# A change to a kernel

A Trainium2 kernel in raw Bass. Each change is traced through the code before it is run; then its result is given, and at the end why.

## The inputs

From the reference program:

~~~python
kernel_name = 'mk_conv_preact_d4_conv_nchw48_r2_64373b'
~~~

The reference program's inputs, by name, type and shape:

~~~text
x: float32 [4, 48, 128, 128]
L0_conv_qkv_w: float32 [144, 48, 1, 1]
L0_conv_dw_w: float32 [144, 1, 3, 3]
L0_conv_proj_w: float32 [48, 48, 1, 1]
L0_conv_temperature: float32 [1, 1, 1]
L1_conv_down_w: float32 [48, 48, 5]
L1_conv_down_b: float32 [48]
L1_conv_right_w: float32 [48, 48, 5]
L1_conv_right_b: float32 [48]
L1_conv_left_w: float32 [48, 48, 5]
L1_conv_left_b: float32 [48]
L2_conv_down_w: float32 [48, 48, 5]
L2_conv_down_b: float32 [48]
L2_conv_right_w: float32 [48, 48, 5]
L2_conv_right_b: float32 [48]
L2_conv_left_w: float32 [48, 48, 5]
L2_conv_left_b: float32 [48]
L3_conv_W1: float32 [48, 16]
L3_conv_b1: float32 [16]
L3_conv_gamma: float32 [8]
L3_conv_beta: float32 [8]
L3_conv_dw_w: float32 [8, 1, 3, 3]
L3_conv_dw_b: float32 [8]
L3_conv_pw_w: float32 [8, 8, 1, 1]
L3_conv_pw_b: float32 [8]
L3_conv_W2: float32 [8, 48]
L3_conv_b2: float32 [48]
~~~

## The kernel

This version passes the check below. Parts that the changes do not touch are left out, as marked.

~~~python
from contextlib import ExitStack
import concourse.bass as bass
from concourse import mybir
ALU = mybir.AluOpType
ACT = mybir.ActivationFunctionType
AX = mybir.AxisListType.X
F32 = mybir.dt.float32
ds = bass.ds
NB, C, H, W = 4, 48, 128, 128
HALF = 64
P = HALF + C
LO, HI = slice(0, C), slice(HALF, P)
K2, J2 = H // 2, W // 2
SUB = K2 * J2
IMG = 2 * SUB
COLS = NB * IMG
BN = 512
NSTAT = IMG // BN
GN_EPS = 1e-5
NORM_FLOOR_SQ = 1e-24
IN_ROWS = 16
IN_COLS = IN_ROWS * W
LOADS = H // IN_ROWS
BLK = 8
NBLK = K2 // BLK
ZSUB = (BLK + 2) * J2
PAIRS = 4 * NBLK
QK = 2 * C
STEPS = H - 1
PASSES = 4
CHUNK = 2048
NCH = COLS // CHUNK
TOK = 48
HID = 16
G = HID // 2
TCOLS = H * W * C // 128
TPAIRS = TCOLS // (2 * TOK)
GROUPS = TPAIRS // 4
GW = W + 2
WQ = 16
NQ = W // WQ
LN_EPS = 1e-5
TWO = 2
X_STATS = 1 + NB * LOADS
SLOTS = (0, 2, 5, 8, 11, 14)
N_CONST = 17 + 2 * G
N_SCAN_DMA = 2 + 6 * 10
N_BAND = G * 3 * 5
ATT_LINKS = 8
MLP_LINKS = 12
class Chain:
    def __init__(self, eng, sem):
        self.eng, self.sem, self.links, self.turn = eng, sem, 0, None
    def enter(self, turn, rate):
        self.turn, self.rate, self.first = turn, rate, self.links
    def leave(self, turns):
        assert self.links == self.first + self.rate, (self.links - self.first, self.rate)
        self.links, self.turn = self.first + turns * self.rate, None
    def link(self, ins):
        ins.then_inc(self.sem, 1)
        self.links += 1
        self.eng.wait_ge(self.sem, self.links if self.turn is None else self.turn * self.rate + self.links)
def build(nc, x, qkv_t, v_w, dw_t, dw_v, proj_t, temp, scan_w, scan_b,
          w1, b1, gamma, beta, gdw, gdw_b, gpw_t, gpw_b, w2, b2,
          ident_c, group_half_c, group_flat_c, saved, flat, out):
    with ExitStack() as ctx:
        def sb(name, shape):
            return ctx.enter_context(nc.sbuf_tensor(name, shape, F32))
        def sem(name):
            return ctx.enter_context(nc.semaphore(name))
# ... lines 71 to 90 left out
        def cut(at, dims, parts=128):
            n = 1
            for m in dims:
                n *= m
            v = work[0:parts, at:at + n]
            if len(dims) == 2:
                v = v.rearrange("p (a b) -> p a b", a=dims[0])
            elif len(dims) == 3:
                v = v.rearrange("p (a b c) -> p a b c", a=dims[0], b=dims[1])
            return v
# ... lines 101 to 130 left out
        toks = image[:, 0:NB * TCOLS].rearrange("p (b n) -> p b n", b=NB)
        xn = image[:, NB * TCOLS:NB * TCOLS + TCOLS]
        hid = image[:, COLS - 2048:COLS]
        x_t = [cut(i * 512, [512]) for i in range(2)]
# ... lines 135 to 143 left out
        dev, dev2, n_t, g_t, chm, spm = (cut(at + i * 1024, [1024]) for i in range(6))
        at += 6 * 1024
        s1, s2, s3, s4, s5 = (cut(at + i * 128, [128]) for i in range(5))
# ... lines 147 to 149 left out
        gam_sb, bet_sb, dwb_sb, pwb_sb, pwr_sb = (gates[:, 72 + 8 * i:80 + 8 * i] for i in range(5))
        band_tmp = [sb(f"band_tmp{i}", [128, 128])[:, :] for i in range(2)]
        w2r_sb = sb("w2r_sb", [128, TOK])
        b2_sb = sb("b2_sb", [128, TOK])
        bank = [ctx.enter_context(nc.psum_tensor(f"bank{i}", [128, 512], F32)) for i in range(8)]
# ... lines 155 to 158 left out
        s_gate_zero = sem("s_gate_zero")
# ... lines 160 to 194 left out
        s_xn = sem("s_xn")
        s_xt_p = sem("s_xt_p")
        s_xt_a = sem("s_xt_a")
        s_xt_v = sem("s_xt_v")
        s_hid = sem("s_hid")
        s_gelu = sem("s_gelu")
        s_ln = sem("s_ln")
        s_ln_a = sem("s_ln_a")
        s_gt_p = sem("s_gt_p")
        s_gt_a = sem("s_gt_a")
        s_gate = sem("s_gate")
        s_proj = sem("s_proj")
        s_add = sem("s_add")
        s_res3 = sem("s_res3")
        s_b2 = sem("s_b2")
        s_out = sem("s_out")
        block = ctx.enter_context(nc.Block())
        def own_wait(eng, semaphore, value):
            value = eng.compute_val(value)
            eng.wait_ge(s_gap, 2)
            eng.wait_ge(semaphore, value)
        SCANS = [(True, False, 0, False), (False, False, 0, True), (True, True, 1, False), (False, True, 2, False)]
        def line(g, along_w, at):
            b = slice(2 * g, 2 * g + 2)
            return image5[:, b, at % 2, :, at // 2] if along_w else image5[:, b, at % 2, at // 2, :]
        def step_at(forward, n):
            return (n, n + 1) if forward else (STEPS - n, STEPS - 1 - n)
        TAPS = [(LO, 0, 0, 1), (LO, 1, 0, 0), (HI, 0, 0, 2), (HI, 1, 0, 1), (LO, 1, 1, 2), (HI, 0, 1, 0)]
        def conv_rows(sub):
            return [(0, 1, -1), (1, 0, 0), (2, 1, 0)] if sub == 0 else [(0, 0, 0), (1, 1, 0), (2, 0, 1)]
        @block.sync
        def _(sp):
            rows = x.rearrange("b c h w -> b c (h w)")
            sp.wait_ge(s_gap, 2)
            with sp.Fori(0, NB) as b:
                with sp.Fori(0, LOADS // 2) as q:
                    for m in range(2):
                        sp.wait_ge(s_split, b * LOADS + q * 2 + m + 1)
                        src = rows[ds(b, 1), :, ds(q * 2 * IN_COLS + m * IN_COLS, IN_COLS)]
                        sp.dma_start(rows_in[m][LO, :], src.rearrange("b c n -> (b c) n")).then_inc(s_load[m], 16)
                        src = rows[ds(b, 1), :, ds(q * 2 * IN_COLS + m * IN_COLS + 1, IN_COLS - 1)]
                        sp.dma_start(rows_in[m][HI, 0:IN_COLS - 1],
                                     src.rearrange("b c n -> (b c) n")).then_inc(s_load[m], 16)
            for b in range(NB):
                sp.wait_ge(s_x1, TWO + (b + 1) * 2 * NBLK)
                sp.dma_start(saved[0][:, b * IMG:(b + 1) * IMG],
                             image[0:P, b * IMG:(b + 1) * IMG]).then_inc(s_save, 16)
            sp.wait_ge(s_save, 16 * NB)
            with sp.Fori(0, NCH // 2) as t:
                for m in range(2):
                    sp.wait_ge(s_res, 2 * t + m + 1)
                    sp.dma_start(kept[m], saved[0][:, ds(t * 2 * CHUNK + m * CHUNK, CHUNK)]).then_inc(s_back[m], 16)
            sp.wait_ge(s_res, TWO + NCH)
            for b in range(NB):
                sp.dma_start(saved[1][:, b * IMG:(b + 1) * IMG],
                             image[0:P, b * IMG:(b + 1) * IMG]).then_inc(s_save, 16)
            sp.wait_ge(s_save, 32 * NB)
            kept_rows = saved[1].rearrange("p (b s n) -> p b s n", b=NB, s=2)
            with sp.Fori(0, NB // 2) as bp:
                with sp.Fori(0, NBLK // 2) as q:
                    for m in range(2):
                        sp.wait_ge(s_res, bp * NBLK + 2 * q + (NCH + m + 1))
                        src = kept_rows[:, ds(2 * bp, 2), :, ds(q * 2 * BN + m * BN, BN)]
                        sp.dma_start(kept[m].rearrange("p (a n) -> p a n", a=4),
                                     src.rearrange("p b s n -> p (b s) n")).then_inc(s_back[m], 16)
            for m in range(2):
                sp.wait_ge(s_flat[m], 32 + 32 * NCH // 2)
            for b in range(NB):
                sp.dma_start(toks[:, b, :], flat[b].rearrange("(p n) -> p n", p=128)).then_inc(s_tok[b], 16)
            grid = flat.rearrange("b (c h w) -> b h c w", c=C, h=H)
            grid_out = out.rearrange("b c h w -> b h c w")
            for b in range(NB):
                sp.wait_ge(s_xn, b + 1)
                dst = toks[:, b, :].rearrange("p (c w) -> p c w", c=C)
                sp.dma_start(dst, grid[b]).then_inc(s_res3, 16)
                sp.wait_ge(s_add, TWO + (b + 1) * 2 * NQ)
                sp.dma_start(grid_out[b], dst).then_inc(s_out, 16)
            sp.wait_ge(s_out, 16 * NB)
        @block.gpsimd
        def _(pool):
            pool_chain = Chain(pool, s_pool)
            def ms(v, value):
                pool_chain.link(nc.gpsimd.memset(v, value))
# ... lines 278 to 280 left out
            for m in range(2):
                nc.gpsimd.memset(rows_in[m][32:HALF, :], 0.0).then_inc(s_gap, 1)
            pool.wait_ge(s_gap, 2)
            for m in range(2):
                ms(blk_n[m], 0.0)
                nc.gpsimd.memset(blk_z[m], 0.0).then_inc(s_border, 1)
                pool.wait_ge(s_border, m + 1)
            ms(ones, 1.0)
            ms(zero_row, 0.0)
# ... lines 290 to 292 left out
            ms(out_w[0], 0.0)
            nc.gpsimd.memset(out_w[1], 0.0).then_inc(s_zero, 1)
            pool.wait_ge(s_zero, 1)
            ms(scan_bias[:, :], 0.0)
            nc.gpsimd.memset(scan_wt[:, :, :, :], 0.0).then_inc(s_scan_w, 1)
            pool.wait_ge(s_scan_w, 1)
            pool.wait_ge(s_split, TWO + NB * LOADS)
            pool.wait_ge(s_const, 16 * N_CONST)
            n = 0
            for c in range(G):
                for dx in range(3):
                    for dy in range(3):
                        tap = gdw_sb[:, c * 9 + dy * 3 + dx:c * 9 + dy * 3 + dx + 1]
                        if dy:
                            pool.wait_ge(s_band, n)
                            ins = nc.gpsimd.tensor_scalar(band_tmp[dy - 1], identp[:, dy:dy + 128], tap, None, ALU.mult)
                            ins.then_inc(s_band, 1)
                            pool.wait_ge(s_band, n + 1)
                            nc.gpsimd.tensor_tensor(band[:, c * 3 + dx, :], band[:, c * 3 + dx, :], band_tmp[dy - 1],
                                                    ALU.add).then_inc(s_band, 1)
                            n += 2
                        else:
                            nc.gpsimd.tensor_scalar(band[:, c * 3 + dx, :], identp[:, 0:128], tap, None,
                                                    ALU.mult).then_inc(s_band, 1)
                            n += 1
            assert n == N_BAND
            pool.wait_ge(s_flat[0], 32 + 32 * NCH // 2)
            pool.wait_ge(s_flat[1], 32 + 32 * NCH // 2)
            ms(w1_sb, 0.0)
            ms(n_pad, 0.0)
            for m in range(2):
                nc.gpsimd.memset(x_t[m][96:128, :], 1.0).then_inc(s_gate_zero, 1)
            pool.wait_ge(s_gate_zero, 2)
            pool.dma_start(w1_sb[0:TOK, 0:HID], w1).then_inc(s_gate_const, 16)
            pool.dma_start(w1_sb[TOK:2 * TOK, HID:2 * HID], w1).then_inc(s_gate_const, 16)
            pool.dma_start(w1_sb[96:97, 0:HID], b1).then_inc(s_gate_const, 16)
            pool.dma_start(w1_sb[96:97, HID:2 * HID], b1).then_inc(s_gate_const, 16)
            pool.wait_ge(s_band, N_BAND)
            nc.gpsimd.tensor_copy(s1[:, 0:WQ], ident[:, 0:WQ]).then_inc(s_band, 1)
            n = N_BAND + 1
            for c in range(1, G):
                pool.wait_ge(s_band, n)
                nc.gpsimd.tensor_tensor(s1[:, 0:WQ], s1[:, 0:WQ], ident[:, c * WQ:(c + 1) * WQ],
                                        ALU.add).then_inc(s_band, 1)
                n += 1
            pool.wait_ge(s_band, n)
            for o in range(G):
                nc.gpsimd.tensor_scalar(pw_k[:, o, :], s1[:, 0:WQ], pwr_sb[:, o:o + 1], None, ALU.mult)
            for e in range(TOK):
                last = nc.gpsimd.tensor_scalar(w2_k[:, e, :], s1[:, 0:WQ], w2r_sb[:, e:e + 1], None, ALU.mult)
            last.then_inc(s_band, 1)
            with pool.Fori(0, NB) as b:
                pool.wait_ge(s_res3, 16 * b + 16)
                v = toks[:, ds(b, 1), :].rearrange("p b (c w) -> p (b c) w", c=C)
                nc.gpsimd.tensor_tensor(v, v, b2_sb[:, :].unsqueeze(2).to_broadcast([128, C, W]),
                                        ALU.add).then_inc(s_b2, 1)
        @block.scalar
        def _(act):
            consts = [(identp[:, :], ident_c), (group_half[:, :], group_half_c), (group_flat[:, :], group_flat_c),
                      (qkv_sb[LO, :], qkv_t), (qkv_sb[HI, :], qkv_t),
                      (dw_sb[LO].rearrange("p a b -> p (a b)"), dw_t.partition_broadcast(C)),
                      (dw_sb[HI].rearrange("p a b -> p (a b)"), dw_t.partition_broadcast(C)),
# ... lines 355 to 362 left out
            for dst, src in consts:
                act.dma_start(dst, src).then_inc(s_const, 16)
            def split(c):
                m, b, k0 = c % 2, c // LOADS, c % LOADS * BLK
                act.wait_ge(s_load[m], 32 * (c // 2 + 1))
                src = rows_in[m].rearrange("p (k s j q) -> p s k j q", k=BLK, s=2, j=J2)[:, :, :, :, 0]
                nc.scalar.copy(image5[:, b, :, k0:k0 + BLK, :], src).then_inc(s_split, 1)
            for c in range(LOADS):
                split(c)
            def deviation(r, c0=0, c1=NB):
                act.wait_ge(s_gn_v, 3 * r + 3)
                nc.scalar.activation(gn_std[:, c0:c1], gn_var[:, c0:c1], ACT.Sqrt).then_inc(s_gn_std, 1)
# ... lines 375 to 394 left out
            def norms(b):
                act.wait_ge(s_sm_v, 5 * b + 1)
                nc.scalar.activation(col[:, 2:3], col[:, 1:2], ACT.Sqrt).then_inc(s_sm_a, 1)
            def exponentials(b):
                act.wait_ge(s_sm_v, 5 * b + 3)
                nc.scalar.activation(probs, logits, ACT.Exp, bias=col[0:C, 5:6],
                                     accum_out=col[0:C, 6:7]).then_inc(s_sm_a, 1)
# ... lines 402 to 441 left out
            for n in range(NBLK):
                act.wait_ge(s_conv, (NB - 1 if n < 2 else NB) * 2 * NBLK + 2 * n - 2)
                stage(NB - 1, n, n % 2)
            act.wait_ge(s_scan_w, 1)
# ... lines 446 to 458 left out
            def normalise(layer):
                act.wait_ge(s_gn, layer + 3)
                act.wait_ge(s_save, (layer + 1) * 16 * NB)
                for b in (2, 3):
                    v = image[0:P, b * IMG:(b + 1) * IMG]
                    last = nc.scalar.activation(v, v, ACT.Identity, bias=gn_shift[0:P, b:b + 1],
                                                scale=gn_scale[0:P, b:b + 1])
                last.then_inc(s_state[1], 1)
            def exchange(along_w, i, n):
                def part(rows, s):
                    v = image5[rows, :, s, :, ds(i, 1)] if along_w else image5[rows, :, s, ds(i, 1), :]
                    return v.rearrange("p b k j -> p b (k j)")
                own_wait(act, s_swap, n + 1)
                nc.scalar.copy(swap_tmp[HI], part(LO, 1)).then_inc(s_swap, 1)
                own_wait(act, s_swap, n + 2)
                nc.scalar.copy(part(LO, 1), part(HI, 0)).then_inc(s_swap, 1)
                own_wait(act, s_swap, n + 3)
                nc.scalar.copy(part(HI, 0), swap_tmp[HI]).then_inc(s_swap, 1)
            for layer in range(2):
                deviation(layer + 2)
# ... lines 479 to 501 left out
            with act.Fori(0, NB // 2) as bp:
                with act.Fori(0, NBLK // 2) as q:
                    for m in range(2):
                        act.wait_ge(s_res, bp * NBLK + 2 * q + (TWO + NCH + m + 1))
                        for i, part in enumerate((LO, HI)):
                            dst = rows[ds(2 * bp + i, 1), :, ds(q * 2 * CHUNK + m * CHUNK, CHUNK)]
                            act.dma_start(dst.rearrange("b c n -> (b c) n"), nat[m][part, :]).then_inc(s_flat[m], 16)
            deviation(4)
            with act.Fori(0, NB) as b:
                for g in range(0, GROUPS, 2):
                    act.wait_ge(s_xt_p, b * GROUPS + g + 1)
                    nc.scalar.copy(x_t[0][0:96, :], bank[0][0:96, :]).then_inc(s_xt_a, 1)
                for i in range(4):
                    act.wait_ge(s_hid, b * GROUPS + 4 * (i + 1))
                    nc.scalar.activation(hid[:, i * 512:(i + 1) * 512], bank[2 + i][:, :], ACT.Gelu).then_inc(s_gelu, 1)
                act.wait_ge(s_gelu, b * 5 + 4)
                nc.scalar.activation(hid, hid, ACT.Gelu).then_inc(s_gelu, 1)
                act.wait_ge(s_ln, b * 2 + 1)
                nc.scalar.activation(s4, s3, ACT.Sqrt).then_inc(s_ln_a, 1)
                act.wait_ge(s_ln, b * 2 + 2)
                act.wait_ge(s_gate_zero, 2)
                nc.scalar.copy(n_pad[:, :, 1:1 + W].rearrange("p c (q w) -> p q c w", q=NQ),
                               spm.rearrange("p (q c w) -> p q c w", q=NQ, c=G)).then_inc(s_ln_a, 1)
                for first, dst in ((1, n_t), (7, g_t)):
                    for i in range(2):
                        act.wait_ge(s_gt_p, b * 8 + first + i)
                        nc.scalar.copy(dst[:, i * 512:(i + 1) * 512], bank[i][:, :]).then_inc(s_gt_a, 1)
        @block.tensor
        def _(pe):
            mm = nc.tensor.matmul
            def group_sums(r, parts, groups, c0=0, c1=NB):
                pe.wait_ge(s_gn_v, 3 * r + 1)
                mm(bank_gn[0:parts, c0:c1], groups, mean_var[0:parts, c0:c1, 0], start=True, stop=True).then_inc(s_gn_mm, 1)
                pe.wait_ge(s_gn_v, 3 * r + 2)
                mm(bank_gn[0:parts, NB + c0:NB + c1], groups, gn_sq[0:parts, c0:c1], start=True, stop=True).then_inc(s_gn_mm, 1)
            pe.wait_ge(s_const, 16 * N_CONST)
            group_sums(0, P, group_half[:, :], 0, 1)
            pe.wait_ge(s_wts, 1)
            def query_keys(stages, pairs, slots, gram_free):
# ... lines 541 to 554 left out
                def gram_pair(i):
                    pe.wait_ge(s_qk_sb, pairs + (i + 1 + TWO))
                    if i == 0:
                        gram_free()
                    for c in range(4):
                        v = qk_sb[i % 2][:, c * QK:(c + 1) * QK]
                        last = mm(bank_gram[0:QK, 0:QK], v, v, start=(i == 0 and c == 0),
                                  stop=(i == PAIRS - 1 and c == 3))
                    last.then_inc(s_gram, 1)
# ... lines 564 to 570 left out
            def key_norms(b):
                own_wait(pe, s_sm_v, 5 * b + 2)
                mm(bank_small[0:C, 0:C], ones, gram_d[:, C:QK], start=True, stop=True).then_inc(s_sm_t, 1)
            def mixing(b):
                own_wait(pe, s_sm_v, 5 * b + 4)
                mm(bank_small[0:C, 64:64 + C], probs_n, proj_sb, start=True, stop=True).then_inc(s_sm_t, 1)
            def tap_weights(b):
                pe.wait_ge(s_sm_v, 5 * b + 5)
                for t in range(9):
                    last = mm(bank_wt[0:P, t * C:(t + 1) * C], v_taps[:, t, :], mix_t, start=True, stop=True)
                last.then_inc(s_sm_t, 1)
# ... lines 582 to 605 left out
            def step(layer, done, scan, n):
                forward, along_w, kind, _ = SCANS[scan]
                at, _ = step_at(forward, n)
                wt = scan_wt[:, 3 * layer + kind]
                for g in range(2):
                    pe.wait_ge(s_state[g], done + (layer * (PASSES * STEPS + 1) + 1))
                    src = line(g, along_w, at)
                    dst = bank[g][0:P, 0:2 * J2].rearrange("p (b j) -> p b j", b=2)
                    mm(dst, wt[:, 1], src, start=True, stop=False)
                    mm(dst[:, :, 1:J2], wt[:, 0], src[:, :, 0:J2 - 1], start=False, stop=False)
                    mm(dst[:, :, 0:J2 - 1], wt[:, 2], src[:, :, 1:J2], start=False, stop=True).then_inc(s_prod[g], 1)
            for layer in range(2):
                group_sums(layer + 2, P, group_half[:, :])
# ... lines 619 to 622 left out
                        pe.wait_ge(s_swap, (2 * layer + 1) * 3 * K2 + 1)
                    for n in range(STEPS):
                        step(layer, scan * STEPS + n, scan, n)
            group_sums(4, 128, group_flat[:, :])
            pe.wait_ge(s_gate_const, 16 * 4)
            pe.wait_ge(s_band, N_BAND + G + 1)
            with pe.Fori(0, NB) as b:
                def turn_tokens(g):
                    if g >= 2:
                        pe.wait_ge((s_xt_a, s_xt_v)[g % 2], b * (GROUPS // 2) + g // 2)
                    for t in range(4):
                        o = (4 * g + t) * 2 * TOK
                        last = nc.tensor.transpose(bank[g % 2][0:2 * TOK, t * 128:(t + 1) * 128],
                                                   xn[:, o:o + 2 * TOK], ident)
                    last.then_inc(s_xt_p, 1)
                def hidden(g):
                    pe.wait_ge((s_xt_a, s_xt_v)[g % 2], b * (GROUPS // 2) + g // 2 + 1)
                    for t in range(4):
                        o = (g % 4 * 4 + t) * 2 * HID
                        last = mm(bank[2 + g // 4][:, o:o + 2 * HID], x_t[g % 2][0:97, t * 128:(t + 1) * 128],
                                  w1_sb, start=True, stop=True)
                    last.then_inc(s_hid, 1)
                pe.wait_ge(s_xn, b + 1)
                turn_tokens(0)
                pe.wait_ge(s_add, b * 2 * NQ + TWO)
                for g in range(1, GROUPS + 1):
                    if g < GROUPS:
                        turn_tokens(g)
                    hidden(g - 1)
                pe.wait_ge(s_ln, b * 2 + 2)
                for q in range(NQ):
                    last = nc.tensor.transpose(bank[q // 4][:, q % 4 * 128:(q % 4 + 1) * 128],
                                               spm[:, q * 128:(q + 1) * 128], ident)
                    if q % 4 == 3:
                        last.then_inc(s_gt_p, 1)
                pe.wait_ge(s_ln_a, b * 2 + 2)
                for c in range(G):
                    for dx in range(3):
                        last = mm(bank[6 + c // 4][:, c % 4 * 128:(c % 4 + 1) * 128], band[:, c * 3 + dx, :],
                                  n_pad[:, c, dx:dx + W], start=(dx == 0), stop=(dx == 2))
                    if c % 4 == 3:
                        last.then_inc(s_gt_p, 1)
                for q in range(NQ):
                    if q % 4 == 0:
                        pe.wait_ge(s_gt_a, b * 4 + q // 4 + 1)
                    last = mm(bank[2 + q // 4][:, q % 4 * 128:(q % 4 + 1) * 128], n_t[:, q * 128:(q + 1) * 128],
                              pw_k.rearrange("p a b -> p (a b)"), start=True, stop=True)
                    if q % 4 == 3:
                        last.then_inc(s_gt_p, 1)
                pe.wait_ge(s_gate, b + 1)
                for q in range(NQ):
                    last = nc.tensor.transpose(bank[q // 4][:, q % 4 * 128:(q % 4 + 1) * 128],
                                               chm[:, q * 128:(q + 1) * 128], ident)
                    if q % 4 == 3:
                        last.then_inc(s_gt_p, 1)
                for q in range(NQ):
                    if q % 4 == 0:
                        pe.wait_ge(s_gt_a, b * 4 + q // 4 + 3)
                    for f in range(2):
                        pe.wait_ge(s_add, b * 2 * NQ + 2 * q + f + 1)
                        mm(bank[4 + f][:, 0:TOK // 2 * WQ], g_t[:, q * 128:(q + 1) * 128],
                           w2_k[:, f * TOK // 2:(f + 1) * TOK // 2, :].rearrange("p a b -> p (a b)"),
                           start=True, stop=True).then_inc(s_proj, 1)
        @block.vector
        def _(dve):
            chain = Chain(dve, s_dve)
            link = chain.link
            v = nc.vector
            stat6 = stats[:, :].rearrange("p (b n) -> p b n", b=NB)
            def take_stats(parts, b, c, src):
                dst = stat6[0:parts, ds(b, 1), ds(c * 6, 6)].rearrange("p b n -> p (b n)")
                return v.bn_stats(dst, src)
            def group_norm(r, parts, n_stat, c0=0, c1=NB):
# ... lines 696 to 702 left out
                link(v.tensor_tensor(gn_sq[p, c], gn_off[p, c], gn_off[p, c], ALU.mult))
                v.tensor_tensor(gn_sq[p, c], gn_sq[p, c], mean_var[p, c, 1], ALU.add).then_inc(s_gn_v, 1)
                dve.wait_ge(s_gn_mm, 2 * r + 2)
                v.tensor_scalar(gn_var[p, c], bank_gn[p, NB + c0:NB + c1], GN_EPS, None, ALU.add).then_inc(s_gn_v, 1)
                dve.wait_ge(s_gn_std, r + 1)
                link(v.reciprocal(gn_scale[p, c], gn_std[p, c]))
                v.scalar_tensor_tensor(out=gn_shift[p, c], in0=gn_mean[p, c], scalar=-1.0, in1=gn_scale[p, c],
                                       op0=ALU.mult, op1=ALU.mult).then_inc(s_gn, 1)
                dve.wait_ge(s_gn, r + 1)
            v.memset(gn_std[:, :], 1.0)
# ... lines 713 to 723 left out
            def x_stats(c):
                dve.wait_ge(s_split, c + 1 + TWO)
                for s in range(2):
                    at = c // LOADS * IMG + s * SUB + c % LOADS * BN
                    last = take_stats(P, c // LOADS, c % LOADS * 2 + s, image[0:P, at:at + BN])
                last.then_inc(s_stat, 1)
# ... lines 730 to 733 left out
            def take_pair(pairs, i):
                dve.wait_ge(s_qk, pairs + (i + 1 + 4))
                dve.wait_ge(s_gram, pairs + (i + 1))
                v.tensor_copy(qk_sb[i % 2], bank[i % 2][:, 0:4 * QK]).then_inc(s_qk_sb, 1)
            def softmax_step(b, t):
                if t == 0:
                    dve.wait_ge(s_gram, b * PAIRS + (PAIRS + TWO))
                    link(v.tensor_copy(gram, bank_gram[0:QK, 0:QK]))
                    link(v.tensor_tensor(gram_d, gram, ident[0:QK, 0:QK], ALU.mult))
                    link(v.tensor_reduce(col[:, 0:1], gram_d, AX, ALU.add))
                    v.tensor_scalar(col[:, 1:2], col[:, 0:1], NORM_FLOOR_SQ, None, ALU.max).then_inc(s_sm_v, 1)
                elif t == 1:
                    dve.wait_ge(s_sm_a, 2 * b + 1)
                    link(v.reciprocal(col[:, 3:4], col[:, 2:3]))
                    v.tensor_scalar(gram_d, ident[0:QK, 0:QK], col[:, 3:4], None, ALU.mult).then_inc(s_sm_v, 1)
                elif t == 2:
                    dve.wait_ge(s_sm_t, 3 * b + 1)
# ... lines 751 to 753 left out
                    link(v.tensor_reduce(col[0:C, 4:5], logits, AX, ALU.max))
                    v.tensor_scalar(col[0:C, 5:6], col[0:C, 4:5], -1.0, None, ALU.mult).then_inc(s_sm_v, 1)
                elif t == 3:
                    dve.wait_ge(s_sm_a, 2 * b + 2)
# ... lines 758 to 768 left out
            def add_block(b, n, staged):
                for sub in range(2):
                    dve.wait_ge(s_conv, b * 2 * NBLK + 2 * n + (2 * NBLK + sub + 1))
                    if staged is not None:
                        dve.wait_ge(s_stage, staged)
                    dst = image5[:, ds(b, 1), sub, ds(n * BLK, BLK), :].rearrange("p b k j -> p (b k j)")
                    v.tensor_tensor(dst, dst, bank_out[sub][0:P, :], ALU.add).then_inc(s_x1, 1)
                    dve.wait_ge(s_x1, b * 2 * NBLK + 2 * n + (sub + 1 + TWO))
                    last = take_stats(P, b, 2 * n + sub, dst)
                return last
# ... lines 779 to 800 left out
            def step(layer, done, scan, n):
                forward, along_w, kind, ahead = SCANS[scan]
                _, at = step_at(forward, n)
                src = (at - 1) % H if ahead else at
                for g in range(2):
                    dve.wait_ge(s_prod[g], done + (layer * PASSES * STEPS + 1))
                    prod = bank[g][0:P, 0:2 * J2].rearrange("p (b j) -> p b j", b=2)
                    v.scalar_tensor_tensor(out=line(g, along_w, at), in0=prod,
                                           scalar=scan_bias[:, 3 * layer + kind:3 * layer + kind + 1],
                                           in1=line(g, along_w, src), op0=ALU.add, op1=ALU.add).then_inc(s_state[g], 1)
            for layer in range(2):
                n_res = layer * NCH
# ... lines 813 to 825 left out
                if layer == 0:
                    with dve.Fori(0, NCH // 4) as t:
                        for m in range(4):
                            dve.wait_ge(s_back[m % 2], t * 32 + (m // 2 + 1) * 16)
                            dst = image[0:P, ds(t * 4 * CHUNK + m * CHUNK, CHUNK)]
                            v.tensor_tensor(dst, dst, kept[m % 2], ALU.add).then_inc(s_res, 1)
                            dve.wait_ge(s_res, 4 * t + (m + 1 + TWO))
                            for c in range(4):
                                src = image[0:P, ds(t * 4 * CHUNK + (m * CHUNK + c * BN), BN)]
# ... lines 835 to 860 left out
            x1 = hid.rearrange("p (w f) -> p w f", f=HID)[:, :, 0:G]
            x2 = hid.rearrange("p (w f) -> p w f", f=HID)[:, :, G:HID]
            dev_v = dev.rearrange("p (w f) -> p w f", f=G)
            dev2_v = dev2.rearrange("p (w f) -> p w f", f=G)
            chm_v = chm.rearrange("p (q c w) -> p q c w", q=NQ, c=G)
            spm_v = spm.rearrange("p (q c w) -> p q c w", q=NQ, c=G)
            with dve.Fori(0, NB) as b:
                chain.enter(b, MLP_LINKS)
                v.tensor_scalar(xn, toks[:, ds(b, 1), :].rearrange("p b n -> p (b n)"), gn_scale[:, ds(b, 1)],
                                gn_shift[:, ds(b, 1)], ALU.mult, ALU.add).then_inc(s_xn, 1)
                for g in range(1, GROUPS, 2):
                    dve.wait_ge(s_xt_p, b * GROUPS + g + 1)
                    if g == 1:
                        dve.wait_ge(s_gate_zero, 2)
                    v.tensor_copy(x_t[1][0:96, :], bank[1][0:96, :]).then_inc(s_xt_v, 1)
                dve.wait_ge(s_gelu, 5 * b + 5)
                link(v.tensor_reduce(s1, x2, AX, ALU.add))
                link(v.scalar_tensor_tensor(out=dev_v, in0=s1.unsqueeze(2).to_broadcast(per_w), scalar=-1.0 / G,
                                            in1=x2, op0=ALU.mult, op1=ALU.add))
                link(v.tensor_tensor(dev2, dev, dev, ALU.mult))
                link(v.tensor_reduce(s2, dev2_v, AX, ALU.add))
                v.tensor_scalar(s3, s2, 1.0 / G, LN_EPS, ALU.mult, ALU.add).then_inc(s_ln, 1)
                dve.wait_ge(s_ln_a, 2 * b + 1)
                link(v.reciprocal(s5, s4))
                link(v.tensor_tensor(dev2_v, dev_v, s5.unsqueeze(2).to_broadcast(per_w), ALU.mult))
                link(v.tensor_tensor(dev2_v, dev2_v, gam_sb.unsqueeze(1).to_broadcast(per_w), ALU.mult))
                v.tensor_tensor(spm_v.rearrange("p q c w -> p q w c"),
                                dev2.rearrange("p (q w f) -> p q w f", q=NQ, f=G),
                                bet_sb.unsqueeze(1).unsqueeze(1).to_broadcast([128, NQ, WQ, G]),
                                ALU.add).then_inc(s_ln, 1)
                dve.wait_ge(s_gt_p, 8 * b + 6)
                for i in range(2):
                    q4 = [128, 4, G, WQ]
                    link(v.tensor_tensor(chm_v[:, 4 * i:4 * i + 4],
                                         bank[2 + i][:, :].rearrange("p (q c w) -> p q c w", q=4, c=G),
                                         pwb_sb.unsqueeze(1).unsqueeze(3).to_broadcast(q4), ALU.add))
                    c4 = [128, NQ, 4, WQ]
                    link(v.tensor_tensor(spm_v[:, :, 4 * i:4 * i + 4, :],
                                         bank[6 + i][:, :].rearrange("p (c q w) -> p q c w", c=4, q=NQ),
                                         dwb_sb[:, 4 * i:4 * i + 4].unsqueeze(1).unsqueeze(3).to_broadcast(c4),
                                         ALU.add))
                link(v.tensor_tensor(chm, chm, spm, ALU.mult))
                v.tensor_tensor(chm_v, chm_v, x1.rearrange("p (q w) c -> p q c w", q=NQ), ALU.mult)\
                    .then_inc(s_gate, 1)
                dve.wait_ge(s_b2, b + 1)
                for q in range(NQ):
                    for f in range(2):
                        dve.wait_ge(s_proj, b * 2 * NQ + 2 * q + f + 1)
                        dst = toks[:, ds(b, 1), :].rearrange("p b (c w) -> p (b c) w", c=C)
                        dst = dst[:, f * TOK // 2:(f + 1) * TOK // 2, q * WQ:(q + 1) * WQ]
                        v.tensor_tensor(dst, dst, bank[4 + f][:, 0:TOK // 2 * WQ].rearrange("p (c w) -> p c w", w=WQ),
                                        ALU.add).then_inc(s_add, 1)
                chain.leave(NB)
def kernel(**inputs):
    import numpy as np
    import concourse.bacc as bacc
    from concourse.bass_utils import run_bass_kernel_spmd as run
    nc = bacc.Bacc("TRN2", target_bir_lowering=False, num_devices=1)
    a = {k: np.asarray(t) for k, t in inputs.items()}
    half = np.concatenate([np.arange(C) // 3, np.full(HALF - C, -1), np.arange(C) // 3])
    flat_group = np.arange(128) // 8
    scans = [a[f"L{n}_conv_{d}_w"] for n in (1, 2) for d in ("down", "right", "left")]
    biases = [a[f"L{n}_conv_{d}_b"] for n in (1, 2) for d in ("down", "right", "left")]
    dw = a["L0_conv_dw_w"].reshape(3 * C, 9)
    arrays = {
        "x": a["x"],
        "qkv_t": a["L0_conv_qkv_w"].reshape(3 * C, C).T,
        "v_w": a["L0_conv_qkv_w"].reshape(3 * C, C)[2 * C:],
        "dw_t": dw.T.reshape(-1),
        "dw_v": dw[2 * C:],
        "proj_t": a["L0_conv_proj_w"].reshape(C, C).T,
        "temp": a["L0_conv_temperature"].reshape(1),
        "scan_w": np.stack([w.transpose(1, 2, 0) for w in scans]),
        "scan_b": np.stack(biases, axis=1),
        "w1": a["L3_conv_W1"], "b1": a["L3_conv_b1"].reshape(1, HID),
        "gamma": a["L3_conv_gamma"], "beta": a["L3_conv_beta"],
        "gdw": a["L3_conv_dw_w"].reshape(-1), "gdw_b": a["L3_conv_dw_b"],
        "gpw_t": a["L3_conv_pw_w"].reshape(G, G).T, "gpw_b": a["L3_conv_pw_b"],
        "w2": a["L3_conv_W2"], "b2": a["L3_conv_b2"],
        "ident_c": np.eye(128, 130, 1, dtype=np.float32),
        "group_half_c": ((half[:, None] == half[None]) & (half[:, None] >= 0)).astype(np.float32) / np.float32(6),
        "group_flat_c": (flat_group[:, None] == flat_group[None]).astype(np.float32) / np.float32(8),
    }
    arrays = {k: np.ascontiguousarray(t) for k, t in arrays.items()}
    aps = {k: nc.dram_tensor(f"in_{k}", t.shape, F32, kind="ExternalInput").ap() for k, t in arrays.items()}
    saved = [nc.dram_tensor(f"saved{i}", (P, COLS), F32).ap() for i in range(2)]
    flat = nc.dram_tensor("flat_rows", (NB, C * H * W), F32).ap()
    out = nc.dram_tensor("out_0", (NB, C, H, W), F32, kind="ExternalOutput").ap()
    build(nc, saved=saved, flat=flat, out=out, **aps)
    r = run(nc, [{f"in_{k}": t for k, t in arrays.items()}], core_ids=[0])
    return r.results[0]["out_0"]
~~~

## The check

Each version is built for the chip and then run in the instruction-level simulator with its race detector on. The run must end, and the outputs must be finite and agree with the reference within bounds. A version can fail by a data race, a semaphore race, a deadlock, NaN or inf, wrong values, a read of memory that it has not written, or a refusal by the build. The simulator fills memory that was never written with NaN and refuses most reads of bytes that still belong to an earlier tile.

## Change 1, to the kernel above

~~~diff
--- before.py
+++ after.py
@@ -47,7 +47,8 @@
 N_SCAN_DMA = 2 + 6 * 10
 N_BAND = G * 3 * 5
 ATT_LINKS = 8
-MLP_LINKS = 12
+MLP_LINKS = 10
+EARLY = 10
 class Chain:
     def __init__(self, eng, sem):
         self.eng, self.sem, self.links, self.turn = eng, sem, 0, None
@@ -202,6 +203,7 @@
         s_ln_a = sem("s_ln_a")
         s_gt_p = sem("s_gt_p")
         s_gt_a = sem("s_gt_a")
+        s_pw_used = sem("s_pw_used")
         s_gate = sem("s_gate")
         s_proj = sem("s_proj")
         s_add = sem("s_add")
@@ -263,12 +265,16 @@
                 sp.dma_start(toks[:, b, :], flat[b].rearrange("(p n) -> p n", p=128)).then_inc(s_tok[b], 16)
             grid = flat.rearrange("b (c h w) -> b h c w", c=C, h=H)
             grid_out = out.rearrange("b c h w -> b h c w")
+            def residual(b):
+                sp.wait_ge(s_xn, b + 1)
+                sp.dma_start(toks[:, b, :].rearrange("p (c w) -> p c w", c=C), grid[b]).then_inc(s_res3, 16)
+            residual(0)
+            residual(1)
             for b in range(NB):
-                sp.wait_ge(s_xn, b + 1)
-                dst = toks[:, b, :].rearrange("p (c w) -> p c w", c=C)
-                sp.dma_start(dst, grid[b]).then_inc(s_res3, 16)
+                if b + 2 < NB:
+                    residual(b + 2)
                 sp.wait_ge(s_add, TWO + (b + 1) * 2 * NQ)
-                sp.dma_start(grid_out[b], dst).then_inc(s_out, 16)
+                sp.dma_start(grid_out[b], toks[:, b, :].rearrange("p (c w) -> p c w", c=C)).then_inc(s_out, 16)
             sp.wait_ge(s_out, 16 * NB)
         @block.gpsimd
         def _(pool):
@@ -507,25 +513,42 @@
                             dst = rows[ds(2 * bp + i, 1), :, ds(q * 2 * CHUNK + m * CHUNK, CHUNK)]
                             act.dma_start(dst.rearrange("b c n -> (b c) n"), nat[m][part, :]).then_inc(s_flat[m], 16)
             deviation(4)
-            with act.Fori(0, NB) as b:
-                for g in range(0, GROUPS, 2):
-                    act.wait_ge(s_xt_p, b * GROUPS + g + 1)
-                    nc.scalar.copy(x_t[0][0:96, :], bank[0][0:96, :]).then_inc(s_xt_a, 1)
+            def take_tokens(b, g):
+                act.wait_ge(s_xt_p, b * GROUPS + (g + 1))
+                nc.scalar.copy(x_t[0][0:96, :], bank[0][0:96, :]).then_inc(s_xt_a, 1)
+            def gelu_twice(b):
                 for i in range(4):
                     act.wait_ge(s_hid, b * GROUPS + 4 * (i + 1))
                     nc.scalar.activation(hid[:, i * 512:(i + 1) * 512], bank[2 + i][:, :], ACT.Gelu).then_inc(s_gelu, 1)
                 act.wait_ge(s_gelu, b * 5 + 4)
                 nc.scalar.activation(hid, hid, ACT.Gelu).then_inc(s_gelu, 1)
+            def take_turned(b, first, dst):
+                for i in range(2):
+                    act.wait_ge(s_gt_p, b * 8 + (first + i))
+                    nc.scalar.copy(dst[:, i * 512:(i + 1) * 512], bank[i][:, :]).then_inc(s_gt_a, 1)
+            def mlp(b, more):
+                for g in range(0, 4 if more else 0, 2):
+                    take_tokens(b + 1, g)
                 act.wait_ge(s_ln, b * 2 + 1)
                 nc.scalar.activation(s4, s3, ACT.Sqrt).then_inc(s_ln_a, 1)
+                for g in range(4, EARLY if more else 0, 2):
+                    take_tokens(b + 1, g)
                 act.wait_ge(s_ln, b * 2 + 2)
-                act.wait_ge(s_gate_zero, 2)
                 nc.scalar.copy(n_pad[:, :, 1:1 + W].rearrange("p c (q w) -> p q c w", q=NQ),
                                spm.rearrange("p (q c w) -> p q c w", q=NQ, c=G)).then_inc(s_ln_a, 1)
-                for first, dst in ((1, n_t), (7, g_t)):
-                    for i in range(2):
-                        act.wait_ge(s_gt_p, b * 8 + first + i)
-                        nc.scalar.copy(dst[:, i * 512:(i + 1) * 512], bank[i][:, :]).then_inc(s_gt_a, 1)
+                take_turned(b, 1, n_t)
+                for g in range(EARLY, GROUPS if more else 0, 2):
+                    take_tokens(b + 1, g)
+                take_turned(b, 7, g_t)
+                if more:
+                    gelu_twice(b + 1)
+            for g in range(0, GROUPS, 2):
+                take_tokens(0, g)
+            act.wait_ge(s_gate_zero, 2)
+            gelu_twice(0)
+            with act.Fori(0, NB - 1) as b:
+                mlp(b, True)
+            mlp(NB - 1, False)
         @block.tensor
         def _(pe):
             mm = nc.tensor.matmul
@@ -626,7 +649,7 @@
             group_sums(4, 128, group_flat[:, :])
             pe.wait_ge(s_gate_const, 16 * 4)
             pe.wait_ge(s_band, N_BAND + G + 1)
-            with pe.Fori(0, NB) as b:
+            def tokens(b, g0, g1):
                 def turn_tokens(g):
                     if g >= 2:
                         pe.wait_ge((s_xt_a, s_xt_v)[g % 2], b * (GROUPS // 2) + g // 2)
@@ -636,25 +659,29 @@
                                                    xn[:, o:o + 2 * TOK], ident)
                     last.then_inc(s_xt_p, 1)
                 def hidden(g):
-                    pe.wait_ge((s_xt_a, s_xt_v)[g % 2], b * (GROUPS // 2) + g // 2 + 1)
+                    pe.wait_ge((s_xt_a, s_xt_v)[g % 2], b * (GROUPS // 2) + (g // 2 + 1))
                     for t in range(4):
                         o = (g % 4 * 4 + t) * 2 * HID
                         last = mm(bank[2 + g // 4][:, o:o + 2 * HID], x_t[g % 2][0:97, t * 128:(t + 1) * 128],
                                   w1_sb, start=True, stop=True)
                     last.then_inc(s_hid, 1)
-                pe.wait_ge(s_xn, b + 1)
-                turn_tokens(0)
-                pe.wait_ge(s_add, b * 2 * NQ + TWO)
-                for g in range(1, GROUPS + 1):
-                    if g < GROUPS:
+                turn_tokens(g0)
+                for g in range(g0 + 1, g1 + 1):
+                    if g < g1:
                         turn_tokens(g)
                     hidden(g - 1)
+            def mlp(b, more):
+                if more:
+                    pe.wait_ge(s_xn, b + 2)
+                    pe.wait_ge(s_gelu, b * 5 + 4)
+                    tokens(b + 1, 0, EARLY)
                 pe.wait_ge(s_ln, b * 2 + 2)
                 for q in range(NQ):
                     last = nc.tensor.transpose(bank[q // 4][:, q % 4 * 128:(q % 4 + 1) * 128],
                                                spm[:, q * 128:(q + 1) * 128], ident)
                     if q % 4 == 3:
                         last.then_inc(s_gt_p, 1)
+                pe.wait_ge(s_add, b * 2 * NQ + TWO)
                 pe.wait_ge(s_ln_a, b * 2 + 2)
                 for c in range(G):
                     for dx in range(3):
@@ -664,11 +691,14 @@
                         last.then_inc(s_gt_p, 1)
                 for q in range(NQ):
                     if q % 4 == 0:
-                        pe.wait_ge(s_gt_a, b * 4 + q // 4 + 1)
-                    last = mm(bank[2 + q // 4][:, q % 4 * 128:(q % 4 + 1) * 128], n_t[:, q * 128:(q + 1) * 128],
+                        pe.wait_ge(s_gt_a, b * 4 + (q // 4 + 1))
+                    last = mm(bank[q // 4][:, q % 4 * 128:(q % 4 + 1) * 128], n_t[:, q * 128:(q + 1) * 128],
                               pw_k.rearrange("p a b -> p (a b)"), start=True, stop=True)
                     if q % 4 == 3:
                         last.then_inc(s_gt_p, 1)
+                if more:
+                    pe.wait_ge(s_pw_used, b * 2 + 2)
+                    tokens(b + 1, EARLY, GROUPS)
                 pe.wait_ge(s_gate, b + 1)
                 for q in range(NQ):
                     last = nc.tensor.transpose(bank[q // 4][:, q % 4 * 128:(q % 4 + 1) * 128],
@@ -677,12 +707,17 @@
                         last.then_inc(s_gt_p, 1)
                 for q in range(NQ):
                     if q % 4 == 0:
-                        pe.wait_ge(s_gt_a, b * 4 + q // 4 + 3)
+                        pe.wait_ge(s_gt_a, b * 4 + (q // 4 + 3))
                     for f in range(2):
-                        pe.wait_ge(s_add, b * 2 * NQ + 2 * q + f + 1)
-                        mm(bank[4 + f][:, 0:TOK // 2 * WQ], g_t[:, q * 128:(q + 1) * 128],
+                        pe.wait_ge(s_add, b * 2 * NQ + (2 * q + f + 1))
+                        mm(bank[6 + f][:, 0:TOK // 2 * WQ], g_t[:, q * 128:(q + 1) * 128],
                            w2_k[:, f * TOK // 2:(f + 1) * TOK // 2, :].rearrange("p a b -> p (a b)"),
                            start=True, stop=True).then_inc(s_proj, 1)
+            pe.wait_ge(s_xn, 1)
+            tokens(0, 0, GROUPS)
+            with pe.Fori(0, NB - 1) as b:
+                mlp(b, True)
+            mlp(NB - 1, False)
         @block.vector
         def _(dve):
             chain = Chain(dve, s_dve)
@@ -864,53 +899,80 @@
             dev2_v = dev2.rearrange("p (w f) -> p w f", f=G)
             chm_v = chm.rearrange("p (q c w) -> p q c w", q=NQ, c=G)
             spm_v = spm.rearrange("p (q c w) -> p q c w", q=NQ, c=G)
-            with dve.Fori(0, NB) as b:
-                chain.enter(b, MLP_LINKS)
+            def affine(b):
                 v.tensor_scalar(xn, toks[:, ds(b, 1), :].rearrange("p b n -> p (b n)"), gn_scale[:, ds(b, 1)],
                                 gn_shift[:, ds(b, 1)], ALU.mult, ALU.add).then_inc(s_xn, 1)
-                for g in range(1, GROUPS, 2):
-                    dve.wait_ge(s_xt_p, b * GROUPS + g + 1)
-                    if g == 1:
-                        dve.wait_ge(s_gate_zero, 2)
-                    v.tensor_copy(x_t[1][0:96, :], bank[1][0:96, :]).then_inc(s_xt_v, 1)
-                dve.wait_ge(s_gelu, 5 * b + 5)
-                link(v.tensor_reduce(s1, x2, AX, ALU.add))
-                link(v.scalar_tensor_tensor(out=dev_v, in0=s1.unsqueeze(2).to_broadcast(per_w), scalar=-1.0 / G,
-                                            in1=x2, op0=ALU.mult, op1=ALU.add))
-                link(v.tensor_tensor(dev2, dev, dev, ALU.mult))
-                link(v.tensor_reduce(s2, dev2_v, AX, ALU.add))
-                v.tensor_scalar(s3, s2, 1.0 / G, LN_EPS, ALU.mult, ALU.add).then_inc(s_ln, 1)
-                dve.wait_ge(s_ln_a, 2 * b + 1)
-                link(v.reciprocal(s5, s4))
-                link(v.tensor_tensor(dev2_v, dev_v, s5.unsqueeze(2).to_broadcast(per_w), ALU.mult))
-                link(v.tensor_tensor(dev2_v, dev2_v, gam_sb.unsqueeze(1).to_broadcast(per_w), ALU.mult))
-                v.tensor_tensor(spm_v.rearrange("p q c w -> p q w c"),
-                                dev2.rearrange("p (q w f) -> p q w f", q=NQ, f=G),
-                                bet_sb.unsqueeze(1).unsqueeze(1).to_broadcast([128, NQ, WQ, G]),
-                                ALU.add).then_inc(s_ln, 1)
+            def take_tokens(b, g):
+                dve.wait_ge(s_xt_p, b * GROUPS + (g + 1))
+                v.tensor_copy(x_t[1][0:96, :], bank[1][0:96, :]).then_inc(s_xt_v, 1)
+            def row_norm(b, i):
+                if i == 0:
+                    dve.wait_ge(s_gelu, 5 * b + 5)
+                    link(v.tensor_reduce(s1, x2, AX, ALU.add))
+                    link(v.scalar_tensor_tensor(out=dev_v, in0=s1.unsqueeze(2).to_broadcast(per_w), scalar=-1.0 / G,
+                                                in1=x2, op0=ALU.mult, op1=ALU.add))
+                elif i == 1:
+                    link(v.tensor_tensor(dev2, dev, dev, ALU.mult))
+                    link(v.tensor_reduce(s2, dev2_v, AX, ALU.add))
+                    v.tensor_scalar(s3, s2, 1.0 / G, LN_EPS, ALU.mult, ALU.add).then_inc(s_ln, 1)
+                elif i == 2:
+                    dve.wait_ge(s_ln_a, 2 * b + 1)
+                    link(v.reciprocal(s5, s4))
+                    link(v.tensor_tensor(dev2_v, dev_v, s5.unsqueeze(2).to_broadcast(per_w), ALU.mult))
+                elif i == 3:
+                    link(v.tensor_tensor(dev2_v, dev2_v, gam_sb.unsqueeze(1).to_broadcast(per_w), ALU.mult))
+                    v.tensor_tensor(spm_v.rearrange("p q c w -> p q w c"),
+                                    dev2.rearrange("p (q w f) -> p q w f", q=NQ, f=G),
+                                    bet_sb.unsqueeze(1).unsqueeze(1).to_broadcast([128, NQ, WQ, G]),
+                                    ALU.add).then_inc(s_ln, 1)
+            def mlp(b, more, even_more):
+                for i in range(4):
+                    row_norm(b, i)
+                    if more:
+                        take_tokens(b + 1, 2 * i + 1)
+                for g in range(9, EARLY if more else 0, 2):
+                    take_tokens(b + 1, g)
                 dve.wait_ge(s_gt_p, 8 * b + 6)
                 for i in range(2):
                     q4 = [128, 4, G, WQ]
-                    link(v.tensor_tensor(chm_v[:, 4 * i:4 * i + 4],
-                                         bank[2 + i][:, :].rearrange("p (q c w) -> p q c w", q=4, c=G),
-                                         pwb_sb.unsqueeze(1).unsqueeze(3).to_broadcast(q4), ALU.add))
+                    v.tensor_tensor(chm_v[:, 4 * i:4 * i + 4],
+                                    bank[i][:, :].rearrange("p (q c w) -> p q c w", q=4, c=G),
+                                    pwb_sb.unsqueeze(1).unsqueeze(3).to_broadcast(q4), ALU.add).then_inc(s_pw_used, 1)
+                for i in range(2):
                     c4 = [128, NQ, 4, WQ]
                     link(v.tensor_tensor(spm_v[:, :, 4 * i:4 * i + 4, :],
                                          bank[6 + i][:, :].rearrange("p (c q w) -> p q c w", c=4, q=NQ),
                                          dwb_sb[:, 4 * i:4 * i + 4].unsqueeze(1).unsqueeze(3).to_broadcast(c4),
                                          ALU.add))
+                dve.wait_ge(s_pw_used, 2 * b + 2)
                 link(v.tensor_tensor(chm, chm, spm, ALU.mult))
+                if more:
+                    take_tokens(b + 1, EARLY + 1)
                 v.tensor_tensor(chm_v, chm_v, x1.rearrange("p (q w) c -> p q c w", q=NQ), ALU.mult)\
                     .then_inc(s_gate, 1)
+                for g in range(EARLY + 3, GROUPS if more else 0, 2):
+                    take_tokens(b + 1, g)
+                if even_more:
+                    affine(b + 2)
                 dve.wait_ge(s_b2, b + 1)
                 for q in range(NQ):
                     for f in range(2):
-                        dve.wait_ge(s_proj, b * 2 * NQ + 2 * q + f + 1)
+                        dve.wait_ge(s_proj, b * 2 * NQ + (2 * q + f + 1))
                         dst = toks[:, ds(b, 1), :].rearrange("p b (c w) -> p (b c) w", c=C)
                         dst = dst[:, f * TOK // 2:(f + 1) * TOK // 2, q * WQ:(q + 1) * WQ]
-                        v.tensor_tensor(dst, dst, bank[4 + f][:, 0:TOK // 2 * WQ].rearrange("p (c w) -> p c w", w=WQ),
+                        v.tensor_tensor(dst, dst, bank[6 + f][:, 0:TOK // 2 * WQ].rearrange("p (c w) -> p c w", w=WQ),
                                         ALU.add).then_inc(s_add, 1)
-                chain.leave(NB)
+            affine(0)
+            dve.wait_ge(s_gate_zero, 2)
+            for g in range(1, GROUPS, 2):
+                take_tokens(0, g)
+            affine(1)
+            with dve.Fori(0, NB - 2) as b:
+                chain.enter(b, MLP_LINKS)
+                mlp(b, True, True)
+                chain.leave(NB - 2)
+            mlp(NB - 2, True, False)
+            mlp(NB - 1, False, False)
 def kernel(**inputs):
     import numpy as np
     import concourse.bacc as bacc
~~~

### Trace

1. The hunks in order:
 - `MLP_LINKS` goes from 12 to 10; `EARLY = 10` and the semaphore `s_pw_used` are new.
 - SP: residual loads become `residual(b)`, with 0 and 1 up front and `b + 2` inside the loop. Touches `toks`, `s_xn`, `s_res3`, `s_add`, `s_out`.
 - Activation: the batch body is split so that token copies of batch b+1 run inside `mlp(b)`. Touches `x_t[0]`, banks 0-5, `hid`, `n_pad`, `n_t`, `g_t`.
 - PE: `tokens(b, g0, g1)`; the next batch's groups 0-9 and 10-15 are placed inside `mlp(b)`; the pointwise product moves from banks 2-3 to 0-1, the last product from 4-5 to 6-7; the `s_add` wait moves.
 - DVE: `affine`, `take_tokens`, `row_norm`, `mlp`; the loop runs NB-2 turns with two turns peeled.

2. Constants. `TCOLS` = 6144, `TPAIRS` = 64, `GROUPS` = 16, `NQ` = 8. Links per batch are 2+2+2+1 from `row_norm`, 2 for the `spm` adds and 1 for `chm`: 10, which meets `leave`'s assertion. After `leave(NB - 2)`, links = first + 20 and the turn is None, so the peeled turns use absolute counts.

3. Does `affine` overwrite `xn` while PE still transposes it? `affine(1)` follows `take_tokens(0, 15)`, which waits `s_xt_p` >= 16, all sixteen groups of batch 0. `affine(b + 2)` follows `take_tokens(b + 1, 15)`, waiting (b+1)*16+16. Since PE matmuls complete in program order, the reads are over.

4. Do the engines deadlock in turn 0? PE waits `s_xn` >= 2 (from `affine(1)`) and `s_gelu` >= 4, then runs turn(0), turn(1), hidden(0), and so on. Activation takes 0 and 2, then waits `s_ln` >= 1; DVE runs row_norm 0, take 1, row_norm 1 (raising `s_ln`), take 3. Take 2 needs turn(2), which needs only take 0 and hidden(0). Row_norm 2 needs the Sqrt, behind takes 0 and 2 only. Then takes 4, 6, 8 alternate with 5, 7, 9; row_norm 3 precedes take 7, so `s_ln` 2 does arrive. PE reaches the `spm` transposes after hidden(9). In the second part, takes 10, 12, 14 on Activation come after the `n_t` copies, and 11, 13, 15 on DVE around `s_gate`; `s_gate` waits only for take 11. No cycle is formed, in the middle or last turn either, where `more` removes the token work.

5. Banks 0 and 1. The `spm` transposes follow hidden(8) and hidden(9), which waited for takes 8 and 9, so both readers are done. Pointwise q=0 waits `s_gt_a` >= 4b+1 and q=4 waits 4b+2, after Activation's read of the same bank. Turn(10) waits `s_pw_used` >= 2b+2, after both DVE reads. The `chm` transposes follow hidden(15). Each reuse is ordered.

6. Banks 2-5 and 6-7. Early hidden(0..9) writes banks 2-4 after `s_gelu` >= 5b+4, when all four reads of batch b's banks are complete; hidden(12..15) writes bank 5 under the same wait. Nothing else in the changed part now uses 2-5. The depthwise product writes 6-7 behind `s_add` >= 16b+2, where `TWO` is the offset, so batch b-1's reads are finished. The last product writes 6-7 behind `s_gate` (the DVE reads of the depthwise result precede it) and `s_add` >= 16b+2q+f+1, the reader two back. That closes the bank question.

7. SBUF reuse. `hid` is overwritten by `gelu_twice(b + 1)` after `take_turned(b, 7, g_t)`, whose `s_gt_p` follows `s_gate`, after DVE's last read of `x1`. `n_pad` and `spm` are held by `s_ln_a` and by DVE's wait `s_gt_p` >= 8b+6 (2 turned, 2 depthwise, 2 pointwise). `x_t[m]` for group g is written after turn(g), which PE issues after hidden(g-2). `chm`'s product waits `s_pw_used`, covering the two adds that lost their links. `x_t` rows 96-127 are covered by `s_gate_zero` in both prologues.

8. The SP hunk. Old order for one trip: `sp.wait_ge(s_xn, b + 1)`, the residual DMA, then `sp.wait_ge(s_add, TWO + (b + 1) * 2 * NQ)` before the next residual. All adds of batch b come after `dve.wait_ge(s_b2, b + 1)`, and `s_b2` after Pool's wait on `s_res3`, so only one residual load was in flight. New order: `residual(0)` waits `s_xn` >= 1 and issues; `residual(1)` waits `s_xn` >= 2 and issues. Does anything between require residual(0) to have landed? The second `s_xn` is `affine(1)`, behind DVE's token copies for batch 0, which read `xn` and PSUM, not the reloaded `toks`. No link to `s_res3` exists on that path.

9. Both DMAs do `.then_inc(s_res3, 16)` and Pool's first trip waits `pool.wait_ge(s_res3, 16 * b + 16)`, that is 16, then adds `b2_sb` into `toks[:, 0]`. The Trainium skill's DMA page states that a DMA's 16 is made of separate completions and that two DMAs in flight on one semaphore can meet a wait for the first with the second's increments. It also states that sharing a queue does not order completion. Thus 16 can be reached with, say, 12 from residual(0) and 4 from residual(1), while part of `toks[:, 0]` is still being written.

10. Could timing close it, since DVE's sixteen-group token phase is long? Time is not an ordering; SP executes no wait on `s_res3`, and Pool's wait happens on another queue. Later trips repeat it: `residual(2)` needs `s_xn` 3, raised in DVE's `mlp(0)` before its `s_b2` wait, so residual(1) and even residual(0) are not known complete. Pool's wait for 32 can then be met partly by residual(2), and its wait for 48 partly by residual(3).

11. The other shared DMA semaphores printed here are total waits (`s_const`, `s_gate_const`, `s_out`, `s_save` with SP waiting 64 before the next set), and `s_tok[b]` is one per batch. Only `s_res3` has partial waits with several loads in flight.

12. Weighing. Banks, SBUF buffers, link counts and progress all close. The unclosed place is `s_res3`: increments of `residual(0)` and `residual(1)` are unordered while Pool waits for 16. The structure is present on every schedule, whether or not data actually goes stale, so a semaphore race is the expected first report; a data race on `toks[:, 0]` would be its consequence and ranks behind it. Left-out lines do not touch this point.

Verdict before the run: it fails with a semaphore race (chance of passing: 7 in 100).

### Result

The version failed with a semaphore race.

~~~text
SemaphoreRace: SP (I-202) increments semaphore 159:s_res3 from 16 to 32 and is not ordered after Pool (I-18163)'s wait for it >= 16, which can be met by SP (I-200) (incremented it to 16) and also by this update: on hardware the wait may pass after either.
~~~

## Trying a fix

Steps 9 and 10 found it: SP I-200 and I-202 are residual(0) and residual(1), raising s_res3 to 16 and 32 under Pool I-18163's wait for 16. Since residual(2) may also precede that wait's end, parity semaphores would not do; each batch needs one.

~~~diff
--- before.py
+++ after.py
@@ -208,5 +208,5 @@
         s_proj = sem("s_proj")
         s_add = sem("s_add")
-        s_res3 = sem("s_res3")
+        s_res3 = [sem(f"s_res3_{i}") for i in range(NB)]
         s_b2 = sem("s_b2")
         s_out = sem("s_out")
@@ -268,5 +268,5 @@
             def residual(b):
                 sp.wait_ge(s_xn, b + 1)
-                sp.dma_start(toks[:, b, :].rearrange("p (c w) -> p c w", c=C), grid[b]).then_inc(s_res3, 16)
+                sp.dma_start(toks[:, b, :].rearrange("p (c w) -> p c w", c=C), grid[b]).then_inc(s_res3[b], 16)
             residual(0)
             residual(1)
@@ -348,6 +348,6 @@
                 last = nc.gpsimd.tensor_scalar(w2_k[:, e, :], s1[:, 0:WQ], w2r_sb[:, e:e + 1], None, ALU.mult)
             last.then_inc(s_band, 1)
-            with pool.Fori(0, NB) as b:
-                pool.wait_ge(s_res3, 16 * b + 16)
+            for b in range(NB):
+                pool.wait_ge(s_res3[b], 16)
                 v = toks[:, ds(b, 1), :].rearrange("p b (c w) -> p (b c) w", c=C)
                 nc.gpsimd.tensor_tensor(v, v, b2_sb[:, :].unsqueeze(2).to_broadcast([128, C, W]),
~~~

Each semaphore now receives one DMA's 16 and Pool waits for all of it, so no other load can meet the wait. The early residual loads stay. Pool's loop is unrolled because the semaphore must be chosen at build time; three more semaphores stay likely within 256, the core's count, of which some are reserved. Pool's adds may now run ahead of DVE, but their s_b2 increments follow in engine order. The main risk is a second fault hidden behind the first in the reordered engine code. Chance of passing: 88 in 100.

The patched version passed the check.

With one load per semaphore, no wait for one residual load can now be met by another's increments, and the run reported no race; the patched version was not run on a chip. The patch cures the fault, keeps the early loads, gives up Pool's loop form and uses three more semaphores. The first try's "each batch needs one" is too strong: two semaphores by parity would also do if SP first waited on `s_b2` before `residual(b + 2)`. "likely within 256" guessed at left-out lines.

## Why change 1 failed

The rule behind the message is this: where DMAs raise a semaphore under a `>=` wait, a DMA's increment that the wait did not count must be ordered after the wait or after the increments it counted. The Trainium skill's DMA page supports it for loads, since a DMA's 16 comes from up to 16 engines that finish independently. Before the change, `sp.wait_ge(s_add, TWO + (b + 1) * 2 * NQ)` stood between loads; those adds follow `s_b2`, hence Pool's wait.

By that rule a chip is exposed too: Pool could add `b2_sb` to parts of `toks[:, 0]` that the load has yet to overwrite. No chip run is shown.

The trace in hindsight. Steps 8 and 9 decided it. Step 11 is false where it says "The other shared DMA semaphores printed here are total waits": `s_load[m]` is waited at `32 * (c // 2 + 1)` and `s_back[m]` at `t * 32 + (m // 2 + 1) * 16`, both partial. They are safe because `s_split` and `s_res` gate each reuse. Its last sentence is false as well: two loads are in flight on `s_load[m]` under a partial wait, which counts both. Step 10's later pairs (waits for 32 and 48) are not in the message, but follow from the same code; in the patched version each batch has its own semaphore, so they are gone. The data race on `toks[:, 0]` in step 12 was not reported; its cause is absent from the patched version. Step 6's `s_add` offset rests on priming in left-out lines.

Step 7 is wrong that `s_gate_zero` covers rows 96-127 of `x_t` in both prologues: Activation waits for it only after its batch-0 copies, which write rows 0-95, and PE's read of row 96 is ordered by `pe.wait_ge(s_gate_const, 16 * 4)`, whose DMAs Pool issues after its own `s_gate_zero` wait. Step 8 is wrong that DVE's token copies read `xn`: they read only `bank[1]`, and PE's transposes read `xn`; its conclusion stands.

To carry over. When DMA loads are hoisted so that two are in flight, check that every increment that a partial wait on their shared semaphore does not count is ordered after that wait or after the increments it counts; otherwise give each in-flight slot its own semaphore and gate its reuse on the consumer.
